# A change to a kernel

A Trainium2 kernel in raw Bass. Each change is traced through the code before it is run; then its result is given, and at the end why.

## The inputs

From the reference program:

~~~python
kernel_name = 'mk_adaln_d1_jaxref_r8_cde214'
_drawn_inputs = setup_inputs
def setup_inputs(seed: int=0):
    np.random.seed(seed)
    _w = jnp.asarray
    def _L0_attn_setup():
        import math
        import jax, jax.numpy as jnp
        import numpy as np
        N_HEADS = 16
        D_EMBED = 128
        key = jax.random.key(seed)
        ks = jax.random.split(key, 5)
        b, l, d = (2, 256, D_EMBED)
        return {'x': jax.random.normal(ks[0], (b, l, d), dtype=jnp.float32), 'w_in': jax.random.normal(ks[1], (3 * d, d), dtype=jnp.float32) * 0.02, 'b_in': jax.random.normal(ks[2], (3 * d,), dtype=jnp.float32) * 0.02, 'w_out': jax.random.normal(ks[3], (d, d), dtype=jnp.float32) * 0.02, 'b_out': jax.random.normal(ks[4], (d,), dtype=jnp.float32) * 0.02}
    _L0_attn_in = _L0_attn_setup()
    def _L0_ffn_setup():
        import jax, jax.numpy as jnp
        import numpy as np
        B, S, D, E, F = (2, 256, 128, 14, 256)
        key = jax.random.key(seed)
        k = jax.random.split(key, 4)
        h = jax.random.normal(k[0], (B, S, D), dtype=jnp.float32)
        router_w = jax.random.normal(k[1], (D, E), dtype=jnp.float32) * 0.02
        w1 = jax.random.uniform(k[2], (E, D, F), dtype=jnp.float32, minval=-1.0, maxval=1.0) * float(np.sqrt(6.0 / D))
        w2 = jax.random.uniform(k[3], (E, F, D), dtype=jnp.float32, minval=-1.0, maxval=1.0) * float(np.sqrt(6.0 / F))
        b1 = jnp.zeros((E, F), dtype=jnp.float32)
        b2 = jnp.zeros((E, D), dtype=jnp.float32)
        return {'h': h, 'router_w': router_w, 'w1': w1, 'b1': b1, 'w2': w2, 'b2': b2}
    _L0_ffn_in = _L0_ffn_setup()
    _L0_c = _w((lambda *s: np.random.randn(*s).astype(np.float32) * 0.05)(32, 128))
    _L0_wmod = _w((lambda *s: np.random.randn(*s).astype(np.float32) * 0.05)(128, 6 * 128) * 128 ** (-0.5))
    _d = {'L0_attn_x': _L0_attn_in['x'], 'L0_attn_w_in': _L0_attn_in['w_in'], 'L0_attn_b_in': _L0_attn_in['b_in'], 'L0_attn_w_out': _L0_attn_in['w_out'], 'L0_attn_b_out': _L0_attn_in['b_out'], 'L0_ffn_router_w': _L0_ffn_in['router_w'], 'L0_ffn_w1': _L0_ffn_in['w1'], 'L0_ffn_b1': _L0_ffn_in['b1'], 'L0_ffn_w2': _L0_ffn_in['w2'], 'L0_ffn_b2': _L0_ffn_in['b2'], 'L0_c': _L0_c, 'L0_wmod': _L0_wmod}
    _x0 = _d['L0_attn_x']
    _d['L0_attn_x'] = jax.random.normal(jax.random.fold_in(jax.random.key(seed), 1), (32, 256, 128), dtype=_x0.dtype)
    del _x0
    return _d
def setup_inputs(seed=0):
    import zlib
    import numpy as np
    out = dict(_drawn_inputs(seed))
    spreads = {'L0_ffn_b1': (0.0, 2.0), 'L0_ffn_b2': (0.0, 2.0)}
    factors = {'L0_attn_w_in': 4.175, 'L0_attn_b_in': 8.0, 'L0_attn_w_out': 4.152, 'L0_attn_b_out': 8.0}
    for name, (base, spread) in spreads.items():
        noise = np.random.default_rng([zlib.crc32(name.encode()), seed]).standard_normal(out[name].shape)
        drawn = base * np.exp(spread * noise) if base else spread * noise
        out[name] = jnp.asarray(drawn.astype(out[name].dtype))
    for name, factor in factors.items():
        out[name] = (out[name] * factor).astype(out[name].dtype)
    return out
~~~

## The kernel

This version passes the check below. Parts that the changes do not touch are left out, as marked.

~~~python
from contextlib import ExitStack
import concourse.bass as bass
from concourse import mybir
from concourse.alu_op_type import AluOpType as ALU
F32 = mybir.dt.float32
BF16 = mybir.dt.bfloat16
I32 = mybir.dt.int32
ACT = mybir.ActivationFunctionType
AX_X = mybir.AxisListType.X
ds = bass.ds
P = 128
D = 128
B = 32
L = 256
LT = L // P
T = B * LT
NTOK = B * L
H = 16
DH = D // H
E = 14
# ... lines 21 to 28 left out
Q_PART = [0, 1, 2, 0, 1, 0]
K_PART = [0, 0, 0, 1, 1, 2]
COMBOS = len(Q_PART)
ROWS = 8
ROOM = NTOK + P
PAD_AT = E * ROOM
H2, X2, GW, ID = 0, D, 2 * D, 3 * D
ROW = 3 * D + 1
NO_TOKEN = float(1 << 20)
SLOTS = 16
NT = T + E - 1
TURNS = NT // SLOTS
# ... lines 41 to 43 left out
X_CHUNKS = [(0, 1), (1, 2), (2, 4), (4, 8), (8, B)]
MODROWS = 5
MOD_GA, MOD_BIAS, MOD_SCALE, MOD_SHIFT, MOD_GB = range(MODROWS)
def need(eng, sem, value):
    if isinstance(value, int) and value <= 0:
        return
    eng.wait_ge(sem, value)
class Steps:
    def __init__(self, eng, sem, held):
        self.eng, self.sem, self.held, self.base, self.n = eng, sem, held, 0, 0
    def then(self, ins):
        self.after(self.did(ins))
# ... lines 56 to 59 left out
    def after(self, n, plain=False):
# ... lines 61 to 71 left out
class Batch:
    def __init__(self, i, k):
        self.i, self.k = i, k
        self.n = k if isinstance(i, int) and i == 0 else TURN * i + k
    def there(self):
        return not isinstance(self.n, int) or 0 <= self.n < B
    def ago(self, j):
        return Batch(self.i, self.k - j)
    def slot(self, ring):
        return self.k % ring
    def earlier(self, ring):
        assert TURN % ring == 0
        if isinstance(self.i, int) and self.i == 0:
            return self.k // ring
        return (TURN // ring) * self.i + self.k // ring
    def done(self, ahead=0):
        if isinstance(self.n, int):
            return min(self.n + 1 + ahead, B)
# ... lines 90 to 95 stand in the diff
    for k in range(PEELED):
        iteration(Batch(0, k))
    turns = (B - PEELED - 4) // TURN
    assert PEELED + 4 + TURN * turns == B
    if before_loop:
        before_loop()
    with eng.Fori(0, turns) as i:
        if steps:
            steps.enter(i, per_turn)
        for n in range(TURN):
            iteration(Batch(i, PEELED + n))
    if steps:
        steps.leave(turns)
    for k in range(PEELED + TURN * turns, B):
        iteration(Batch(0, k))
    drain()
def in_range(j):
    return not isinstance(j, int) or 0 <= j < NT
def over_tiles(eng, step, lag):
# ... lines 115 to 119 left out
    for j in range(TURNS * SLOTS, NT + lag):
        step(j, j % SLOTS, j // SLOTS)
def build_adaln_attention_moe(nc, x, w_qkv, b_qk, b_v, w_out, b_out, router_w, w1x, w2, b2, c_t, wmod,
                              ident, before, expert_row, first_row, tile_numbers, token_numbers, out):
    with ExitStack() as ctx:
        def sb(name, shape, dt=F32):
            return ctx.enter_context(nc.sbuf_tensor(name, shape, dt))
        def ps(name, shape, dt=F32):
            return ctx.enter_context(nc.psum_tensor(name, shape, dt))
        def sem(name):
            return ctx.enter_context(nc.semaphore(name))
        def dram(name, shape, dt=F32):
            return nc.dram_tensor(name, shape, dt, kind="Internal").ap()
        mod_rows = dram("mod_rows", (B, MODROWS * D))
        parts_dram = dram("parts_dram", (2, 2, 3, P, L), BF16)
        table = dram("table", (PAD_AT + P, ROW))
# ... lines 136 to 138 left out
        ident_s = sb("ident_s", [P, P])
# ... lines 140 to 147 left out
        b_out_s = sb("b_out_s", [B, D])
# ... lines 149 to 152 left out
        expert_s = sb("expert_s", [P, 3, E])
        c_s = sb("c_s", [P, B])
        silu_s = sb("silu_s", [P, 3, B])
        wmod_s = sb("wmod_s", [P, 6 * D])
        mod_s = sb("mod_s", [B, 6 * D])
        rows_out = sb("rows_out", [B, MODROWS, D])
        mod_tmp = sb("mod_tmp", [B, 3, 2 * D])
        shift_a = sb("shift_a", [P, B])
# ... lines 161 to 167 stand in the diff
        out_room = sb("out_room", [P, SLOTS, D])
        q_stack = [sb(f"q_stack{p}", [P, HALF, L], BF16) for p in range(2)]
        k_stack = [sb(f"k_stack{p}", [P, HALF, L], BF16) for p in range(2)]
        bn1 = sb("bn1", [P, LT, 6])
        bn2 = sb("bn2", [P, LT, 6])
# ... lines 173 to 177 left out
        h_t = [sb(f"h_t{r}", [P, L]) for r in range(TURN)]
# ... lines 179 to 186 left out
        mod_b = [sb(f"mod_b{r}", [P, MODROWS, D]) for r in range(TURN)]
# ... lines 188 to 194 left out
        exp_l = sb("exp_l", [P, LT, E])
# ... lines 196 to 200 left out
        place_i = [sb(f"place_i{r}", [P, LT], I32) for r in range(3)]
        next_row = sb("next_row", [P, E])
        token_id = sb("token_id", [P, LT], I32)
        count_f = sb("count_f", [P, 8, E])
        count_i = sb("count_i", [P, 2, E], I32)
# ... lines 206 to 218 stand in the diff
        hid = sb("hid", [P, BUFS, FH, P])
        y_biased_s = sb("y_biased_s", [P, 2, D])
        y_gated_s = sb("y_gated_s", [P, 2, D])
        out_s = [out_room[:, s, :] for s in range(SLOTS)]
        scores = ps("scores", [P, RING, 1024])
# ... lines 224 to 235 left out
        map_out = [side_a[0:1, n * NT:n * NT + NT] for n in range(2)]
# ... lines 237 to 244 left out
        x_loaded = [sem(f"x_loaded{n}") for n in range(len(X_CHUNKS))]
# ... lines 246 to 253 left out
        mod_b_loaded = [sem(f"mod_b_loaded{r}") for r in range(TURN)]
        pad_set = sem("pad_set")
        pad_stored = sem("pad_stored")
# ... lines 257 to 292 left out
        expl_ready = sem("expl_ready")
        hot_ready = sem("hot_ready")
        ranked = sem("ranked")
        counted = sem("counted")
        placed = sem("placed")
# ... lines 298 to 308 stand in the diff
        w1_ready = sem("w1_ready")
        hid_done = sem("hid_done")
        hid_ready = sem("hid_ready")
        y_done = sem("y_done")
        y_biased = sem("y_biased")
# ... lines 314 to 321 left out
        def load_many(eng, row, at, n, low, high):
            return nc.values_load_multi_w_load_instructions(
                row[0:1, ds(at, n)], (eng.engine,), min_val=low, max_val=high,
                skip_runtime_bounds_check_because="counts and experts are bounded by the shapes")[1]
        def split_by(eng, steps, b):
            eng.wait_ge(qk_ready, b.done())
# ... lines 328 to 330 left out
            steps.then(eng.tensor_copy(parts[:, p, :, 0, :], qk[:, :, :]))
            steps.then(eng.tensor_tensor(rest[:, :, :], qk[:, :, :], parts[:, p, :, 0, :], ALU.subtract))
            steps.plain()
            steps.then(eng.tensor_copy(parts[:, p, :, 1, :], rest[:, :, :]))
            eng.tensor_tensor(parts[:, p, :, 2, :], rest[:, :, :], parts[:, p, :, 1, :], ALU.subtract).then_inc(parts_ready, 1)
        def load_stacks_by(eng, p, sides):
            for side in sides:
                to, part_of = ((q_stack, Q_PART), (k_stack, K_PART))[side]
                for n, part in enumerate(part_of):
                    src = parts_dram[p, side, part].rearrange("(c g) t -> c (g t)", g=HALF)
                    eng.dma_start(to[p][n:P:ROWS, :, :].rearrange("c g t -> c (g t)"), src).then_inc(stacked[p], 16)
        @block.sync
        def _(sp):
            steps = Steps(sp, sp_held, sp_held)
            sp.dma_start(c_s[:, :], c_t).then_inc(c_loaded, 16)
            def load_x(n):
                t = slice(LT * X_CHUNKS[n][0], LT * X_CHUNKS[n][1])
                sp.dma_start(x_s[:, t, :], x_tiles[:, t, :]).then_inc(x_loaded[n], 16)
            load_x(0)
            sp.dma_start(w_qkv_s[:, :, :], w_qkv).then_inc(w_qk_loaded, 16)
            load_x(1)
            sp.dma_start(w_out_s[:, :], w_out).then_inc(w_in_loaded, 16)
            sp.dma_start(b_out_s[:, :], b_out.broadcast_to([B, D])).then_inc(w_in_loaded, 16)
            sp.dma_start(router_s[:, :], router_w).then_inc(w_in_loaded, 16)
            load_x(2)
            def store_parts(b):
                p = b.slot(2)
                sp.wait_ge(parts_ready, b.done())
                sp.dma_start(parts_dram[p].rearrange("q s r t -> r (q s) t"),
# ... lines 360 to 365 stand in the diff
            store_parts(Batch(0, 1))
            load_stacks_by(sp, 1, (0, 1))
            sp.wait_ge(mod_ready, 1)
# ... lines 369 to 374 stand in the diff
                if b.ago(-2).there():
# ... lines 376 to 391 stand in the diff
                need(sp, out_stored[s], 16 * turn)
                sp.dma_start(rows_in[s][:, :], table[ds(rows_of_turn[s], P), :]).then_inc(rows_loaded[s], 16)
            rows_of_turn = []
            over_tiles(sp, load, 0)
            for s in range(SLOTS):
                sp.wait_ge(out_stored[s], 16 * len(range(s, NT, SLOTS)))
        @block.gpsimd
        def _(pool):
# ... lines 400 to 405 left out
            pool.memset(pad_tile[:, 0:ID], 0.0).then_inc(pad_set, 1)
            pool.memset(pad_tile[:, ID:ROW].bitcast(I32), int(NO_TOKEN)).then_inc(pad_set, 1)
# ... lines 408 to 410 left out
            def mod_row(b, r):
                return mod_b[b.slot(TURN)][:, r:r + 1, :].broadcast_to([P, LT, D])
            def root(count):
                pool.wait_ge(stats, count)
                var = mv[:, :, :, 1:2].rearrange("p k t o -> p (k t o)")
                steps.then(pool.tensor_tensor(rstd[:, 0, :], var, eps_s[:, :], ALU.add))
                pool.tensor_tensor(rstd[:, 1, :], rstd[:, 0, :], minus_half[:, :], ALU.pow).then_inc(rstd_ready, 1)
            def normalise_x(b):
                x_b = x_s[:, ds(LT * b.n, LT), :]
                pool.tensor_tensor(centred1[:, :, :], x_b, mv[:, 0, :, 0:1].broadcast_to([P, LT, D]), ALU.subtract).then_inc(centred, 1)
                pool.wait_ge(rstd_ready, b.n + 1)
                pool.wait_ge(centred, b.done())
                root_of = rstd[:, 1, 0:LT].rearrange("p (t o) -> p t o", o=1).broadcast_to([P, LT, D])
                pool.tensor_tensor(xhat1[b.slot(2)][:, :, :], centred1[:, :, :], root_of, ALU.mult).then_inc(xhat1_ready, 1)
            def attention_rows(b):
                pool.wait_ge(inverted, b.done())
                need(pool, att_turned, b.n)
                def each_head(v):
                    return v.rearrange("p (n o) -> p n o", o=1).broadcast_to([P, LT * H, DH])
                pool.tensor_tensor(att[:, :, :].rearrange("p t (h d) -> p (t h) d", d=DH), each_head(exp_sum[:, b.slot(2), :]),
                                   each_head(inverse[:, :]), ALU.mult).then_inc(att_ready, 1)
            def gate(b):
                pool.wait_ge(mod_b_loaded[b.slot(TURN)], 16 * b.earlier(TURN) + 16)
                need(pool, projected, b.n)
                pool.tensor_tensor(w_gated[:, :], w_out_s[:, :], mod_b[b.slot(TURN)][:, MOD_GA, :], ALU.mult).then_inc(gated, 1)
            def add_bias(b):
                x_b = x_s[:, ds(LT * b.n, LT), :]
                pool.tensor_tensor(x_b, x_b, mod_row(b, MOD_BIAS), ALU.add).then_inc(biased, 1)
            def modulate2(b):
                pool.wait_ge(xhat2_ready, b.done())
                steps.then(pool.tensor_tensor(h_scaled[:, :, :], xhat2[:, :, :], mod_row(b, MOD_SCALE), ALU.mult))
# ... lines 442 to 448 stand in the diff
                                   batch_s[:, :].rearrange("p (t o) -> p t o", o=1), ALU.add)
                steps.then(pool.tensor_tensor(token_id[:, :], token_id[:, :], batch_s[:, :], ALU.add))
# ... lines 451 to 456 stand in the diff
                    pool.indirect_dma_start(table, bass.IndirectOffsetOnAxis(ap=place_i[r][:, t:t + 1], axis=0),
                                            rows[r][:, t, :], None).then_inc(scattered[r], 16)
            for n in range(3):
                root(n + 1)
                normalise_x(Batch(0, n))
            pool.wait_ge(w_in_loaded, 16 * LOADS_IN)
            def load_late(b):
                if b.n == 0:
                    t = slice(LT * X_CHUNKS[4][0], LT * X_CHUNKS[4][1])
                    pool.dma_start(x_s[:, t, :], x_tiles[:, t, :]).then_inc(x_loaded[4], 16)
                if b.n == 1:
                    pool.dma_start(w1x_s[:, :, :], w1x).then_inc(w_moe_loaded, 16)
                if b.n == 2:
# ... lines 470 to 477 stand in the diff
                root(b.n + 4)
                if b.ago(1).there():
                    attention_rows(b.ago(1))
                if b.ago(2).there():
                    modulate2(b.ago(2))
# ... lines 483 to 487 left out
                    add_bias(b.ago(1))
                if b.ago(-3).there():
                    normalise_x(b.ago(-3))
                if b.ago(3).there():
# ... lines 492 to 503 stand in the diff
                scatter(last)
            over_batches(pool, iteration, drain, steps, TURN * STEPS_POOL)
            def store(j, s, turn):
                pool.wait_ge(out_ready, j + 1)
                steps.plain()
                pool.indirect_dma_start(out_rows, bass.IndirectOffsetOnAxis(ap=rows_in[s][:, ID:ROW].bitcast(I32), axis=0),
# ... lines 510 to 512 left out
        def _(act):
# ... lines 514 to 517 left out
            act.dma_start(ident_s[:, :], ident).then_inc(w_qk_loaded, 16)
# ... lines 519 to 529 left out
            def take_att(b):
                act.wait_ge(att_turned, b.done())
                need(act, opt_t_ready, b.n)
                act.copy(att_t[:, :], att_p).then_inc(att_t_ready, 1)
            def router_exp(b):
                act.wait_ge(below_ready, b.done())
                act.activation(exp_l[:, :, :], below[:, :, :], ACT.Exp).then_inc(expl_ready, 1)
            def iteration(b):
# ... lines 538 to 541 left out
                    if i == 4 and b.ago(1).there():
                        take_att(b.ago(1))
            def drain():
                last = Batch(0, B - 1)
                router_exp(last.ago(2))
# ... lines 547 to 552 stand in the diff
            act.dma_start(before_f[:, :], before).then_inc(w_in_loaded, 16)
            act.dma_start(expert_s[:, :, :], expert_row.broadcast_to([P, 3 * E])).then_inc(w_in_loaded, 16)
            act.dma_start(tile_no[:, :], tile_numbers).then_inc(w_in_loaded, 16)
            act.dma_start(token_id[:, :], token_numbers).then_inc(w_in_loaded, 16)
            act.dma_start(next_row[:, :], first_row.broadcast_to([P, E])).then_inc(w_in_loaded, 16)
# ... lines 558 to 560 left out
            over_batches(act, iteration, drain)
            def gelu(j, s, turn):
# ... lines 563 to 566 left out
                if in_range(j - AT_W1):
# ... lines 568 to 570 left out
                    for f in range(FH):
                        last = act.activation(hid[:, k % BUFS, f, :], hidden[k % 2][:, f * P:f * P + P], ACT.Gelu,
# ... lines 573 to 576 left out
        def _(pe):
# ... lines 578 to 580 left out
            for n in range(2):
                last = pe.matmul(scores[:, 1, n * 512:n * 512 + B], wmod_s[:, n * D:n * D + D], silu, start=True, stop=True)
            last.then_inc(mod_done, 1)
            for n in range(2):
                last = pe.matmul(scores[0:B, 0, n * 512:n * 512 + 3 * D], silu, wmod_s[:, n * 3 * D:(n + 1) * 3 * D], start=True, stop=True)
            last.then_inc(mod_done, 1)
            def turn_x(b):
                pe.wait_ge(xhat1_ready, b.done())
                need(pe, h_ready, b.n)
                need(pe, x2_ready, b.n - 3)
                for t in range(LT):
                    last = pe.transpose(xhat_p[:, t * P:t * P + P], xhat1[b.slot(2)][:, t, :], ident_s[:, :])
                last.then_inc(xhat1_turned, 1)
            def project_q(b):
                pe.wait_ge(h_ready, b.done())
                need(pe, qk_ready, b.n)
                need(pe, counted, b.n - 4)
                pe.matmul(side_b[:, 0:L], w_qk_s[:, 0, :], h_t[b.slot(TURN)][:, :], start=True, stop=True)
            def project_k(b):
                pe.matmul(side_b[:, L:2 * L], w_qk_s[:, 1, :], h_t[b.slot(TURN)][:, :], start=True, stop=True).then_inc(qk_done, 1)
            def score(b, i):
# ... lines 602 to 606 left out
                for j in range(2):
                    for e in range(2):
                        r = slice(64 * e, 64 * e + 64)
                        at = e * 512 + j * L
                        last = pe.matmul(scores[:, c, at:at + L], q_stack[p][r, g + j, t * P:t * P + P],
                                         k_stack[p][r, g + j, :], start=True, stop=True)
                last.then_inc(scored, 1)
            def turn_att(b):
                pe.wait_ge(att_ready, b.done())
                pe.wait_ge(h_ready, b.done(3))
# ... lines 617 to 621 left out
            def project_v(b):
                pe.wait_ge(att_t_ready, b.done())
                pe.matmul(v_p, w_qkv_s[:, 2, :], h_t[b.slot(TURN)][:, :], start=True, stop=True).then_inc(v_done, 1)
            def project_out(b):
                pe.wait_ge(opt_t_ready, b.done())
                pe.wait_ge(gated, b.done())
# ... lines 628 to 630 left out
            def turn_h2(b):
                pe.wait_ge(h2_ready, b.done())
                pe.wait_ge(qk_ready, b.done(4))
                if not b.ago(-4).there():
                    need(pe, counted, b.n)
                for t in range(LT):
                    last = pe.transpose(h2_turn[:, t * P:t * P + P], rows[b.slot(3)][:, t, H2:H2 + D], ident_s[:, :])
                last.then_inc(h2_turned, 1)
            def route(b):
                pe.wait_ge(h2_t_ready, b.done())
                for t in range(LT):
                    last = pe.matmul(logit_p[:, t * E:t * E + E], h2_t[:, t * P:t * P + P], router_s[:, :], start=True, stop=True)
                last.then_inc(logits_done, 1)
            def rank(b):
                pe.wait_ge(hot_ready, b.done())
# ... lines 646 to 657 left out
            def iteration(b):
# ... lines 659 to 677 left out
                if b.ago(2).there():
                    turn_h2(b.ago(2))
                if b.ago(1).there():
                    project_v(b.ago(1))
                score(b, 7)
                if b.ago(2).there():
                    route(b.ago(2))
            def drain():
# ... lines 686 to 696 stand in the diff
                rank(last)
# ... lines 698 to 704 stand in the diff
            experts = []
            def tile(j, s, turn):
                if s == 0:
                    experts[:] = load_many(pe, expert_late, SLOTS * turn, SLOTS, 0, E - 1)
                if in_range(j):
                    pe.wait_ge(rows_loaded[s], 16 * turn + 16)
                    need(pe, x_t_ready, j - 1)
                    pe.transpose(turned[s % 2], rows_in[s][:, H2:H2 + D], ident_s[:, :]).then_inc(x_turned, 1)
# ... lines 713 to 721 left out
                if in_range(j - AT_W2):
# ... lines 723 to 725 left out
                    for f in range(FH):
                        last = pe.matmul(expert_out[k % 2], hid[:, k % BUFS, f, :], w2_s[:, ds(experts[s], 1), f, :],
# ... lines 728 to 731 left out
        def _(dve):
# ... lines 733 to 737 left out
            steps.then(dve.tensor_scalar(silu_s[:, 0, :], silu_s[:, 0, :], 1.0, None, ALU.add))
            steps.then(dve.reciprocal(silu_s[:, 1, :], silu_s[:, 0, :]))
            dve.tensor_tensor(silu_s[:, 2, :], c_s[:, :], silu_s[:, 1, :], ALU.mult).then_inc(silu_done, 1)
# ... lines 741 to 745 left out
            def x_row(b, t):
                return x_s[:, ds(LT * b.n + t, 1), :].rearrange("p t d -> p (t d)")
            def x2_row(b, t):
                return rows[b.slot(3)][:, t, X2:X2 + D]
            def stats_x(b):
                if isinstance(b.n, int):
                    dve.wait_ge(x_loaded[next(n for n, c in enumerate(X_CHUNKS) if c[0] <= b.n < c[1])], 16)
                sums_of_rows(lambda t: x_row(b, t), bn1, "x")
            def stats_x2(b):
                dve.wait_ge(x2_ready, b.done())
                steps.plain()
                sums_of_rows(lambda t: x2_row(b, t), bn2, "rows")
            def means(of_x, of_rows, taken=0):
                if of_x:
                    need(dve, xhat1_ready, taken)
                    steps.after(step["x"], plain=True)
                    for t in range(LT):
                        last = dve.bn_aggr(mv[:, 0, t, :], bn1[:, t, :])
                if of_rows:
                    steps.after(step["rows"], plain=True)
                    for t in range(LT):
                        last = dve.bn_aggr(mv[:, 1, t, :], bn2[:, t, :])
                last.then_inc(stats, 1)
            def normalise_x2(b, count):
                dve.wait_ge(rstd_ready, count)
                need(dve, h2_ready, b.n)
                for t in range(LT):
                    last = dve.tensor_scalar(xhat2[:, t, :], x2_row(b, t), mv[:, 1, t, 0:1], rstd[:, 1, LT + t:LT + t + 1],
                                             ALU.subtract, ALU.mult)
                last.then_inc(xhat2_ready, 1)
            def make_h(b):
                dve.wait_ge(xhat1_turned, b.done())
                dve.tensor_scalar(h_t[b.slot(TURN)][:, :], xhat_p, scale_a[:, ds(b.n, 1)], shift_a[:, ds(b.n, 1)],
                                  ALU.mult, ALU.add).then_inc(h_ready, 1)
            def take_qk(b):
                dve.wait_ge(qk_done, b.done())
                need(dve, parts_ready, b.n)
                dve.tensor_tensor(qk[:, :, :], side_b[:, :].rearrange("p (s t) -> p s t", s=2),
                                  b_qk_s[:, :].rearrange("p (s o) -> p s o", o=1).broadcast_to([P, 2, L]), ALU.add).then_inc(qk_ready, 1)
            def row_max(b, i):
                dve.wait_ge(scored, PAIRS * b.n + i + 1)
                t, g = i // 4, i % 4 * 2
                to = neg_max[:, b.slot(2), t * H:t * H + H].rearrange("p (e g) -> p e g", e=2)[:, :, g:g + 2]
                dve.tensor_reduce(to, scores[:, (PAIRS * b.k + i) % RING, :].rearrange("p (e j m) -> p e j m", e=2, j=2),
                                  AX_X, ALU.max, negate=True).then_inc(maxed, 1)
            def invert_sums(b):
                dve.wait_ge(exped, PAIRS * b.n + PAIRS)
                need(dve, att_ready, b.n)
                dve.reciprocal(inverse[:, :], exp_sum[:, b.slot(2), :]).then_inc(inverted, 1)
            def weigh_values(b):
                dve.wait_ge(v_done, b.done())
                dve.scalar_tensor_tensor(out=opt_t[:, :], in0=v_p, scalar=b_v_s[:, 0:1], in1=att_t[:, :],
                                         op0=ALU.add, op1=ALU.mult).then_inc(opt_t_ready, 1)
            def take_h2(b):
                dve.wait_ge(h2_turned, b.done())
                need(dve, logits_done, b.n)
                dve.tensor_copy(h2_t[:, :], h2_turn).then_inc(h2_t_ready, 1)
            def residual(b):
                dve.wait_ge(projected, b.done())
                dve.wait_ge(biased, b.done())
                r = b.slot(3)
                need(dve, scattered[r], 16 * LT * b.earlier(3))
                dve.tensor_tensor(rows[r][:, :, X2:X2 + D], x2_p.rearrange("p (t d) -> p t d", t=LT),
                                  x_s[:, ds(LT * b.n, LT), :], ALU.add).then_inc(x2_ready, 1)
# ... lines 810 to 814 left out
            def highest(b):
                dve.wait_ge(logits_done, b.done())
                step["top"] = steps.did(dve.tensor_reduce(top[:, :], logits, AX_X, ALU.max))
            def compare(b):
                steps.after(step["top"])
                dve.tensor_tensor(below[:, :, :], logits, bcast(top[:, :]), ALU.subtract).then_inc(below_ready, 1)
            def candidates(b):
                dve.wait_ge(below_ready, b.done())
# ... lines 823 to 830 left out
            def find_place(b):
                dve.wait_ge(ranked, b.done())
                step["place"] = steps.did(dve.tensor_tensor(place[:, 0], rank_p[:, 0:LT * E].rearrange("p (t e) -> p t e", t=LT),
                                                            per_tile(next_row[:, :]), ALU.add))
            def own_place(b):
                steps.after(step["place"])
                dve.tensor_tensor(next_row[:, :], next_row[:, :], total_p, ALU.add).then_inc(counted, 1)
                step["own"] = steps.did(dve.tensor_tensor(place[:, 1], place[:, 0], one_hot[:, 0:LT, :], ALU.mult))
            def note_place(b):
                steps.after(step["own"])
                dve.tensor_reduce(place_i[b.slot(3)][:, :], place[:, 1], AX_X, ALU.max).then_inc(placed, 1)
            def weigh(b):
                dve.wait_ge(expl_ready, b.done())
                step["weight"] = steps.did(dve.tensor_reduce(weight[:, 0, :], exp_l[:, :, :], AX_X, ALU.add))
            def invert_weight(b):
                steps.after(step["weight"])
                need(dve, weighted, b.n)
                dve.reciprocal(weight[:, 1, :], weight[:, 0, :]).then_inc(weighed, 1)
            stats_x(Batch(0, 0))
            means(True, False)
# ... lines 851 to 853 left out
            dve.tensor_scalar(b_qk_s[:, 0:1], b_qk_s[:, 0:1], SCALE, None, ALU.mult).then_inc(weights_scaled, 1)
            for n in range(2):
                dve.tensor_scalar(w_qk_s[:, n, :].rearrange("p (e d g) -> p e d g", e=2, d=DH),
                                  w_qkv_s[:, n, :].rearrange("p (e g d) -> p e d g", e=2, g=HALF),
                                  (SCALE, 1.0)[n], None, ALU.mult).then_inc(weights_scaled, 1)
            dve.wait_ge(weights_scaled, 3)
            dve.wait_ge(mod_done, 1)
            dve.tensor_copy(shift_a[:, :], scores[:, 1, 0:B])
            steps.then(dve.tensor_scalar(scale_a[:, :], scores[:, 1, 512:512 + B], 1.0, None, ALU.add))
            make_h(Batch(0, 0))
            stats_x(Batch(0, 1))
            means(True, False)
# ... lines 866 to 870 left out
            def take_mod():
                dve.wait_ge(mod_done, 2)
                for n in range(2):
                    dve.tensor_copy(mod_s[:, n * 3 * D:(n + 1) * 3 * D], scores[0:B, 0, n * 512:n * 512 + 3 * D]).then_inc(mod_taken, 1)
            def modulate():
                dve.wait_ge(mod_taken, 2)
                for n, chunk in enumerate((2, 5)):
                    g = mod_s[:, chunk * D:chunk * D + D]
                    w = slice(n * D, n * D + D)
                    steps.then(dve.tensor_scalar(mod_tmp[:, 0, w], g, 0.0, 2.0, ALU.is_ge, ALU.mult))
                    steps.then(dve.tensor_scalar(mod_tmp[:, 1, w], g, -1.0, None, ALU.mult))
                    steps.then(dve.tensor_tensor(mod_tmp[:, 2, w], mod_tmp[:, 1, w], g, ALU.max))
                    steps.then(dve.tensor_scalar(mod_tmp[:, 1, w], mod_tmp[:, 2, w], 0.25, None, ALU.max))
                    steps.then(dve.tensor_scalar(mod_tmp[:, 2, w], mod_tmp[:, 0, w], -1.0, None, ALU.add))
                    steps.then(dve.tensor_tensor(rows_out[:, (0, 4)[n], :], mod_tmp[:, 1, w], mod_tmp[:, 2, w], ALU.mult))
                dve.tensor_tensor(rows_out[:, 1, :], rows_out[:, 0, :], b_out_s[:, :], ALU.mult)
                dve.tensor_scalar(rows_out[:, 2, :], mod_s[:, 4 * D:5 * D], 1.0, None, ALU.add)
# ... lines 888 to 891 left out
            split_by(dve, steps, Batch(0, 1))
            stats_x(Batch(0, 2))
            means(True, False)
            dve.wait_ge(w_in_loaded, 16 * LOADS_IN)
            modulate()
# ... lines 897 to 902 stand in the diff
                if routed.there():
                    highest(routed)
                if fresh.there():
                    stats_x(fresh)
# ... lines 907 to 914 left out
                if norm.there():
                    residual(norm)
                    stats_x2(norm)
                row_max(b, 2)
                if fresh.there() or norm.there():
                    means(fresh.there(), norm.there(), b.n + 3)
# ... lines 921 to 927 left out
                if norm.there():
                    normalise_x2(norm, b.n + 4)
                if tail.there():
                    invert_sums(tail)
                if routed.there():
                    weigh(routed)
                    invert_weight(routed)
# ... lines 935 to 937 left out
                row_max(b, 5)
                row_max(b, 6)
                if norm.there():
                    take_h2(norm)
# ... lines 942 to 947 stand in the diff
                highest(routed)
                compare(routed)
                candidates(routed)
# ... lines 951 to 980 stand in the diff
                highest(last)
                compare(last)
# ... lines 983 to 1023 stand in the diff
            dve.tensor_scalar(tile_row[:, 0:NT], map_out[1], float(PAD_AT), None, ALU.add).then_inc(map_ready, 1)
            dve.wait_ge(map_ready, 1)
            dve.wait_ge(w_moe_loaded, 48)
            now, late = [], []
            def tile(j, s, turn):
                if s == 0:
                    now[:] = load_many(dve, expert_now, SLOTS * turn, SLOTS, 0, E - 1)
                    late[:] = load_many(dve, expert_late, SLOTS * turn, SLOTS, 0, E - 1)
                n, k = j - AT_W2, (s - AT_W2) % SLOTS
                if in_range(n):
                    dve.wait_ge(y_done, n + 1)
                    dve.tensor_tensor(y_biased_s[:, k % 2, :], expert_out[k % 2],
                                      b2_s[:, ds(late[s], 1), :].rearrange("p o d -> p (o d)"), ALU.add).then_inc(y_biased, 1)
                if in_range(j):
                    need(dve, hid_ready, j - BUFS + 1)
                    dve.tensor_copy(w1_e[:, s % BUFS, :], w1x_s[:, ds(now[s], 1), :].rearrange("p o f -> p (o f)")).then_inc(w1_ready, 1)
                if in_range(n):
                    dve.wait_ge(y_biased, n + 1)
                    dve.tensor_tensor(y_gated_s[:, k % 2, :], y_biased_s[:, k % 2, :], rows_in[k][:, GW:GW + D],
                                      ALU.mult).then_inc(y_gated, 1)
                n, k = j - AT_OUT, (s - AT_OUT) % SLOTS
                if in_range(n):
                    dve.wait_ge(y_gated, n + 1)
                    dve.tensor_tensor(out_s[k][:, :], y_gated_s[:, k % 2, :], rows_in[k][:, X2:X2 + D], ALU.add).then_inc(out_ready, 1)
            over_tiles(dve, tile, AT_OUT)
def _laid_out(inp):
# ... lines 1050 to 1055 left out
    arrays = {
# ... lines 1057 to 1070 left out
        "expert_row": np.concatenate([E - experts, experts, experts * ROOM]).astype(np.float32).reshape(1, 3 * E),
        "first_row": (experts * ROOM).astype(np.float32).reshape(1, E),
        "tile_numbers": np.stack([P * np.arange(NT) - PAD_AT, np.arange(NT)], axis=1).astype(np.float32),
# ... lines 1074 to 1090 left out
~~~

## The check

Each version is built for the chip and then run in the instruction-level simulator with its race detector on. The run must end, and the outputs must be finite and agree with the reference within bounds. A version can fail by a data race, a semaphore race, a deadlock, NaN or inf, wrong values, a read of memory that it has not written, or a refusal by the build. The simulator fills memory that was never written with NaN and refuses most reads of bytes that still belong to an earlier tile.

## Change 1, to the kernel above

~~~diff
--- before.py
+++ after.py
@@ -90,6 +90,7 @@
         return self.n + 1 + ahead
 PEELED = 4
 TURN = 6
+PADS_AT = [1, 2, 3]
 STEPS_POOL = 6
 STEPS_DVE = 8
 def over_batches(eng, iteration, drain, steps=None, per_turn=0, before_loop=None):
@@ -161,7 +162,7 @@
         scale_a = sb("scale_a", [P, B])
         minus_half = sb("minus_half", [P, 2 * LT])
         eps_s = sb("eps_s", [P, 2 * LT])
-        zero_s = sb("zero_s", [P, 2])
+        gelu_first = sb("gelu_first", [P, 2])
         batch_s = sb("batch_s", [P, LT], I32)
         pad_tile = sb("pad_tile", [P, ROW])
         x_s = sb("x_s", [P, T, D])
@@ -206,13 +207,15 @@
         tile_no = sb("tile_no", [NT, 2])
         x_room = x_s[:, :, :].rearrange("p t d -> p (t d)")
         in_expert = sb("in_expert", [NT, 3, E])
-        sums_of = sb("sums_of", [NT, 3, E])
-        map_p = sb("map_p", [NT, 3, E])
-        map_f = sb("map_f", [NT, 5])
+        below_it = sb("below_it", [NT, E, E])
+        tiles_below = sb("tiles_below", [NT, E, E])
+        sums_of = sb("sums_of", [NT, 4, E])
+        first_row_e = sb("first_row_e", [NT, E])
+        map_p = sb("map_p", [NT, 4, E])
+        map_f = sb("map_f", [NT, 8])
         expert_now = sb("expert_now", [1, (TURNS + 2) * SLOTS], I32)
         expert_late = sb("expert_late", [1, (TURNS + 2) * SLOTS], I32)
         tile_row = sb("tile_row", [1, (TURNS + 1) * SLOTS], I32)
-        end_row = sb("end_row", [1, 16], I32)
         rows_in = [x_room[:, s * ROW:s * ROW + ROW] for s in range(SLOTS)]
         x_t = sb("x_t", [P, BUFS, P])
         w1_e = sb("w1_e", [P, BUFS, W1X])
@@ -298,11 +301,9 @@
         weighed = sem("weighed")
         weighted = sem("weighted")
         scattered = [sem(f"scattered{r}") for r in range(3)]
-        ends_ready = sem("ends_ready")
         map_set = sem("map_set")
         map_turned = sem("map_turned")
         map_ready = sem("map_ready")
-        tails_padded = sem("tails_padded")
         rows_loaded = [sem(f"rows_loaded{s}") for s in range(SLOTS)]
         x_turned = sem("x_turned")
         x_t_ready = sem("x_t_ready")
@@ -360,6 +361,7 @@
                              parts[:, p].rearrange("r q s t -> r (q s) t")).then_inc(parts_stored, 16)
                 sp.wait_ge(parts_stored, 16 * b.n + 16)
                 steps.plain()
+            sp.wait_ge(pad_set, 2)
             sp.wait_ge(stacks_set, 4)
             store_parts(Batch(0, 0))
             load_stacks_by(sp, 0, (0,))
@@ -369,6 +371,14 @@
             sp.dma_start(mod_rows, rows_out[:, :, :].rearrange("b r d -> b (r d)")).then_inc(mod_stored, 16)
             load_x(3)
             sp.wait_ge(mod_stored, 16)
+            def pad_rows(e):
+                sp.dma_start(table[ds(ROOM * e, P), :], pad_tile[:, :]).then_inc(pad_stored, 16)
+            def pad_front(b):
+                if isinstance(b.n, int):
+                    if b.n in PADS_AT:
+                        pad_rows(E - PADS_AT.index(b.n))
+                elif (b.k - PEELED) % 2 == 0:
+                    pad_rows(TURN // 2 * b.i + (b.k - PEELED) // 2)
             def iteration(b):
                 r = b.slot(TURN)
                 sp.dma_start(mod_b[r][:, :, :], mod_rows[ds(b.n, 1), :].broadcast_to([P, MODROWS * D])).then_inc(mod_b_loaded[r], 16)
@@ -376,16 +386,12 @@
                     store_parts(b.ago(-2))
                     sp.wait_ge(scored, PAIRS * b.n + PAIRS)
                     load_stacks_by(sp, b.slot(2), (0, 1))
+                pad_front(b)
             over_batches(sp, iteration, lambda: None)
-            sp.wait_ge(ends_ready, 1)
-            sp.wait_ge(pad_stored, 16)
-            ends = load_many(sp, end_row, 0, E, 0, E * ROOM)
-            for e in range(E):
-                sp.dma_start(table[ds(ends[e], P), :], pad_tile[:, :]).then_inc(tails_padded, 16)
+            sp.wait_ge(pad_stored, 16 * (E + 1))
+            sp.wait_ge(map_ready, 1)
             for r in range(3):
                 sp.wait_ge(scattered[r], 16 * LT * len(range(r, B, 3)))
-            sp.wait_ge(tails_padded, 16 * E)
-            sp.wait_ge(map_ready, 1)
             def load(j, s, turn):
                 if s == 0:
                     rows_of_turn[:] = load_many(sp, tile_row, SLOTS * turn, SLOTS, 0, PAD_AT)
@@ -442,7 +448,6 @@
                 pool.tensor_tensor(rows[b.slot(3)][:, :, H2:H2 + D], h_scaled[:, :, :], mod_row(b, MOD_SHIFT),
                                    ALU.add).then_inc(h2_ready, 1)
             def scatter(b):
-                pool.wait_ge(placed, b.done())
                 pool.wait_ge(weighed, b.done())
                 r = b.slot(3)
                 pool.tensor_tensor(rows[r][:, :, ID:ROW].bitcast(I32), token_id[:, :].rearrange("p (t o) -> p t o", o=1),
@@ -451,6 +456,7 @@
                 pool.tensor_tensor(rows[r][:, :, GW:GW + D], mod_row(b, MOD_GB),
                                    weight[:, 1, :].rearrange("p (t o) -> p t o", o=1).broadcast_to([P, LT, D]),
                                    ALU.mult).then_inc(weighted, 1)
+                pool.wait_ge(placed, b.done())
                 pool.wait_ge(weighted, b.done())
                 steps.plain()
                 for t in range(LT):
@@ -470,8 +476,6 @@
                     pool.dma_start(w2_s[:, :, :, :], w2).then_inc(w_moe_loaded, 16)
                 if b.n == 3:
                     pool.dma_start(b2_s[:, :, :], b2.broadcast_to([P, E * D])).then_inc(w_moe_loaded, 16)
-                    pool.wait_ge(pad_set, 2)
-                    pool.dma_start(table[PAD_AT:PAD_AT + P, :], pad_tile[:, :]).then_inc(pad_stored, 16)
             def iteration(b):
                 if isinstance(b.n, int):
                     load_late(b)
@@ -492,12 +496,12 @@
                     scatter(b.ago(3))
             def drain():
                 last = Batch(0, B - 1)
+                root(B + 4)
+                modulate2(last.ago(1))
                 attention_rows(last)
                 gate(last)
                 add_bias(last)
-                root(B + 4)
                 scatter(last.ago(2))
-                modulate2(last.ago(1))
                 root(B + 5)
                 modulate2(last)
                 scatter(last.ago(1))
@@ -547,6 +551,8 @@
                 take_att(last)
                 router_exp(last.ago(1))
                 router_exp(last)
+                act.wait_ge(expl_ready, B)
+                act.activation(gelu_first[:, :], exp_l[:, 0, 0:2], ACT.Gelu)
             act.wait_ge(b_qk_turned, 32)
             act.dma_start(b_qk_s[:, :], b_qk_dram).then_inc(w_qk_loaded, 16)
             act.dma_start(b_v_s[:, :], b_v.rearrange("o d -> d o")).then_inc(w_qk_loaded, 16)
@@ -686,11 +692,11 @@
                 last = Batch(0, B - 1)
                 project_out(last.ago(1))
                 rank(last.ago(2))
+                turn_h2(last.ago(1))
                 turn_att(last)
+                route(last.ago(1))
                 project_v(last)
-                turn_h2(last.ago(1))
                 project_out(last)
-                route(last.ago(1))
                 rank(last.ago(1))
                 turn_h2(last)
                 route(last)
@@ -698,7 +704,7 @@
             over_batches(pe, iteration, drain)
             pe.wait_ge(map_set, 1)
             for n in range(2):
-                last = pe.matmul(map_out[n], map_f[:, 3 + n:4 + n], ident_s[0:NT, 0:NT], start=True, stop=True)
+                last = pe.matmul(map_out[n], map_f[:, 6 + n:7 + n], ident_s[0:NT, 0:NT], start=True, stop=True)
             last.then_inc(map_turned, 1)
             pe.wait_ge(map_ready, 1)
             pe.wait_ge(w_moe_loaded, 48)
@@ -897,6 +903,17 @@
             dve.wait_ge(xhat1_ready, 3)
             steps.plain()
             dve.tensor_copy(before_s[:, :], before_f[:, :])
+            def prepare_map():
+                dve.tensor_scalar(next_row[:, :], next_row[:, :], float(P), None, ALU.add)
+                e_row = expert_s[0:NT, 1, :]
+                of_e = e_row.rearrange("p (e o) -> p e o", o=1).broadcast_to([NT, E, E])
+                than_e = e_row.rearrange("p (o e) -> p o e", o=1).broadcast_to([NT, E, E])
+                dve.tensor_tensor(below_it[:, :, :], of_e, than_e, ALU.is_gt)
+                dve.tensor_scalar(first_row_e[:, :], expert_s[0:NT, 2, :], float(P), None, ALU.add)
+                dve.memset(sums_of[:, 0, :], 1.0)
+                steps.then(dve.tensor_copy(sums_of[:, 1, :], e_row))
+                for v in (expert_now, expert_late, tile_row):
+                    steps.then(dve.memset(v[:, :], 0))
             def iteration(b):
                 ahead, fresh = b.ago(-2), b.ago(-3)
                 tail, norm, routed = b.ago(1), b.ago(2), b.ago(3)
@@ -942,6 +959,9 @@
                 if tail.there():
                     weigh_values(tail)
                 row_max(b, 7)
+            def before_loop():
+                dve.wait_ge(x_loaded[4], 16)
+                prepare_map()
             def drain():
                 last = Batch(0, B - 1)
                 routed = last.ago(2)
@@ -951,30 +971,30 @@
                 choose(routed)
                 mark(routed)
                 norm = last.ago(1)
-                invert_sums(last)
                 residual(norm)
                 stats_x2(norm)
                 means(False, True)
                 find_place(routed)
                 own_place(routed)
                 note_place(routed)
+                normalise_x2(norm, B + 4)
+                invert_sums(last)
                 weigh(routed)
                 invert_weight(routed)
-                normalise_x2(norm, B + 4)
+                take_h2(norm)
                 weigh_values(last)
-                take_h2(norm)
-                residual(last)
-                stats_x2(last)
-                means(False, True)
                 highest(norm)
                 compare(norm)
                 candidates(norm)
                 choose(norm)
                 mark(norm)
-                normalise_x2(last, B + 5)
+                residual(last)
+                stats_x2(last)
+                means(False, True)
                 find_place(norm)
                 own_place(norm)
                 note_place(norm)
+                normalise_x2(last, B + 5)
                 weigh(norm)
                 invert_weight(norm)
                 take_h2(last)
@@ -983,41 +1003,34 @@
                 candidates(last)
                 choose(last)
                 mark(last)
+                weigh(last)
+                invert_weight(last)
                 find_place(last)
                 own_place(last)
                 note_place(last)
-                weigh(last)
-                invert_weight(last)
-            over_batches(dve, iteration, drain, steps, TURN * STEPS_DVE, lambda: dve.wait_ge(x_loaded[4], 16))
+            over_batches(dve, iteration, drain, steps, TURN * STEPS_DVE, before_loop)
             first_e = expert_s[:, 2, :]
             dve.wait_ge(counted, B)
-            dve.tensor_copy(end_row[:, 0:E], next_row[0:1, :]).then_inc(ends_ready, 1)
-            steps.then(dve.tensor_tensor(count_f[:, 0, :], next_row[:, :], first_e, ALU.subtract))
-            steps.then(dve.tensor_scalar(count_i[:, 0, :], count_f[:, 0, :], float(P - 1), None, ALU.add))
+            steps.then(dve.scalar_tensor_tensor(out=count_i[:, 0, :], in0=next_row[:, :], scalar=float(P - 1 - P), in1=first_e,
+                                                op0=ALU.add, op1=ALU.subtract))
             steps.then(dve.tensor_scalar(count_i[:, 1, :], count_i[:, 0, :], P.bit_length() - 1, None, ALU.arith_shift_right))
-            steps.then(dve.tensor_copy(count_f[:, 2, :], count_i[:, 1, :]))
-            at, shift = 2, 1
-            while shift < E:
-                to = {2: 3, 3: 4, 4: 3}[at]
-                dve.tensor_copy(count_f[:, to, 0:shift], count_f[:, at, 0:shift])
-                steps.then(dve.tensor_tensor(count_f[:, to, shift:E], count_f[:, at, shift:E], count_f[:, at, 0:E - shift], ALU.add))
-                at, shift = to, 2 * shift
-            steps.then(dve.tensor_tensor(count_f[:, 5, :], count_f[:, at, :], count_f[:, 2, :], ALU.subtract))
-            steps.then(dve.tensor_scalar(count_f[:, 6, :], count_f[:, 5, :], -float(P), None, ALU.mult))
-            dve.tensor_tensor(sums_of[:, 2, :], count_f[0:NT, 6, :], first_e[0:NT], ALU.add)
-            dve.memset(sums_of[:, 0, :], 1.0)
-            dve.tensor_copy(sums_of[:, 1, :], expert_s[0:NT, 1, :])
-            tile = tile_no[:, 1:2].broadcast_to([NT, E])
-            dve.tensor_tensor(in_expert[:, 0, :], tile, count_f[0:NT, 5, :], ALU.is_ge)
-            steps.then(dve.tensor_tensor(in_expert[:, 1, :], tile, count_f[0:NT, at, :], ALU.is_ge))
+            steps.then(dve.tensor_copy(count_f[:, 0, :], count_i[:, 1, :]))
+            dve.tensor_scalar(sums_of[:, 3, :], next_row[0:NT, :], -float(P + PAD_AT), None, ALU.add)
+            tiles = count_f[0:NT, 0, :].rearrange("p (o e) -> p o e", o=1).broadcast_to([NT, E, E])
+            steps.then(dve.tensor_tensor(tiles_below[:, :, :], below_it[:, :, :], tiles, ALU.mult))
+            steps.then(dve.tensor_reduce(count_f[0:NT, 1, :], tiles_below[:, :, :], AX_X, ALU.add))
+            steps.then(dve.tensor_tensor(count_f[0:NT, 2, :], count_f[0:NT, 1, :], count_f[0:NT, 0, :], ALU.add))
+            dve.scalar_tensor_tensor(out=sums_of[:, 2, :], in0=count_f[0:NT, 1, :], scalar=-float(P), in1=first_row_e[:, :],
+                                     op0=ALU.mult, op1=ALU.add)
+            tile = tile_no[:, 1:2].rearrange("p (a o) -> p a o", o=1).broadcast_to([NT, 2, E])
+            steps.then(dve.tensor_tensor(in_expert[:, 0:2, :], tile, count_f[0:NT, 1:3, :], ALU.is_ge))
             steps.then(dve.tensor_tensor(in_expert[:, 2, :], in_expert[:, 0, :], in_expert[:, 1, :], ALU.subtract))
-            steps.then(dve.tensor_tensor(map_p[:, :, :], in_expert[:, 2:3, :].broadcast_to([NT, 3, E]), sums_of[:, :, :], ALU.mult))
-            steps.then(dve.tensor_reduce(map_f[:, 0:3], map_p[:, :, :], AX_X, ALU.add))
-            dve.tensor_copy(map_f[:, 3:4], map_f[:, 1:2])
-            steps.then(dve.tensor_tensor(map_p[:, 0, 0:1], tile_no[:, 0:1], map_f[:, 0:1], ALU.mult))
-            dve.tensor_tensor(map_f[:, 4:5], map_p[:, 0, 0:1], map_f[:, 2:3], ALU.add).then_inc(map_set, 1)
-            for v in (expert_now, expert_late, tile_row):
-                steps.then(dve.memset(v[:, :], 0))
+            steps.then(dve.tensor_tensor(map_p[:, :, :], in_expert[:, 2:3, :].broadcast_to([NT, 4, E]), sums_of[:, :, :], ALU.mult))
+            steps.then(dve.tensor_reduce(map_f[:, 0:4], map_p[:, :, :], AX_X, ALU.add))
+            dve.tensor_copy(map_f[:, 6:7], map_f[:, 1:2])
+            steps.then(dve.scalar_tensor_tensor(out=map_f[:, 4:5], in0=map_f[:, 0:1], scalar=tile_no[:, 0:1], in1=map_f[:, 2:3],
+                                                op0=ALU.mult, op1=ALU.add))
+            dve.tensor_tensor(map_f[:, 7:8], map_f[:, 4:5], map_f[:, 3:4], ALU.min).then_inc(map_set, 1)
             dve.wait_ge(map_turned, 1)
             dve.tensor_copy(expert_now[:, 0:NT], map_out[0])
             dve.tensor_copy(expert_late[:, AT_W2:NT + AT_W2], map_out[0])
~~~

### Trace

1. Hunks in order.
- Constants: `PADS_AT` is added.
- Buffers: `zero_s` becomes `gelu_first`. `below_it`, `tiles_below` and `first_row_e` are new. `sums_of` and `map_p` grow to 4 rows and `map_f` to 8 columns. `end_row` goes.
- Semaphores: `ends_ready` and `tails_padded` go.
- sync: it waits `pad_set` 2. `pad_front` writes pads during the batches, in place of the tail pads. The final waits become `pad_stored` and `map_ready`.
- gpsimd: the `placed` wait moves later in `scatter`, the `PAD_AT` pad store goes, and the drain is reordered.
- scalar: an early Gelu on `exp_l`.
- tensor: drain reorder, and the map matmul reads columns 6 and 7.
- vector: `prepare_map` runs through `before_loop`, the drain is reordered, and the map arithmetic is rewritten.

2. Pad counts. `PADS_AT.index` gives experts 14, 13, 12 at b = 1, 2, 3. There are (32-4-4)/6 = 4 turns. In a turn, k = 4, 6, 8 give 3i+0, 3i+1, 3i+2, which is 0..2 on the first, 6..8 on the third and 9..11 on the last. The tail b = 28..31 gives none. That is 15 stores and 240 increments, equal to `16 * (E + 1)`. ROOM = 8320, and pad_rows(14) begins at 116480 = PAD_AT, so it ends exactly at the table's end.

3. Does `pad_tile` exist before its store? The two pad memsets each raise `pad_set`, and sync waits for 2 before its first batch. The removed pool wait guarded only the removed store.

4. Intended layout. Rows e*8320..+127 are pads and tokens start at e*8320+128. The map computes `next_row - 1 - first_e` = count+127, shifts by 7, and gets ceil(count/128). `below_it` is 1 where e > e', so the reduce gives an exclusive prefix, and count_f[2] an inclusive one. Row 3 of `sums_of` is end-128-PAD_AT, and row 2 is first+128-128*prefix. The minimum selects a final tile that ends at the last token. Inactive tiles get min(0,0), then PAD_AT. The arithmetic fits the layout, and all integers are below 2^24.

5. Operands. `scalar_tensor_tensor` takes SBUF inputs starting at partition 0; `tile_no[:, 0:1]` is a [NT,1] scalar. map_f columns 6 and 7 are both written before `map_set`. Column 5 is unread. The full-width access `below_it` is [77,14,14], 784 bytes per partition, so growth is small.

6. When is P added to `next_row`? The only line is `dve.tensor_scalar(next_row[:, :], next_row[:, :], float(P), None, ALU.add)` in `prepare_map`, called only from `before_loop`. `over_batches` first runs `for k in range(PEELED): iteration(Batch(0, k))`, k = 0..3, and then `before_loop()`. The loaded value is still `"first_row": (experts * ROOM)`.

7. Is a batch placed before that? The lines of the iteration that call `find_place` are left out, but a count decides it. `dve.wait_ge(counted, B)` requires 32 `own_place` calls. The drain prints three (batches 29, 30, 31). The other 29 must come from iterations 0..31. Loop and tail hold 24+4 = 28 iterations. With one call per iteration, at least one lies among the peeled ones. The `routed = b.ago(3)` pattern puts it at k = 3, batch 0. This agrees with the printed `weigh(routed)` in the iteration, the pool's `scatter(b.ago(3))`, and drains that begin at `last.ago(2)` on vector, tensor and gpsimd.

8. Consequence, with c0 the batch 0 tokens of expert e. `find_place` for batch 0 uses next_row = e*8320, so those tokens go to rows e*8320+0..c0-1. Afterwards next_row = e*8320+c0, and `prepare_map` makes it e*8320+c0+128. Batches 1..31 start there. The final value is e*8320+128+count, so the map looks normal. Tiles of an expert with count at least 128 start at e*8320+128. Rows 128..128+c0-1, for c0 up to 128, are written by nobody: pads end at 127 and later tokens begin at 128+c0. For larger c0 there are still 128 unwritten rows.

9. Can anything fill that gap? Tail pads are removed, the other pad is at PAD_AT, and scatter writes only placed rows. So the load of `rows_in[s]` reads never-written DRAM rows, filled with NaN. `rows_in[s]` is what `pe.transpose(turned[s % 2], rows_in[s][:, H2:H2 + D], ...)` and the expert calculation read, on the way to `y_gated_s` and `out_s`. Batch 0 tokens are also missed by full-size experts, or replaced by pads. NaN on the way is therefore certain on every schedule where an expert has at least 128 tokens and any from batch 0; 8192 tokens over 14 experts force a large expert, and typical routing gives it some of batch 0's 256 tokens.

10. Is there also a race on `table`? Batch 0's scatter into e*8320..+c0-1 overlaps `pad_rows(e)`. Sync waits for scores and parts, not `scattered`, before the pads. Nothing orders these writes; the Trainium skill says DMAs are ordered only by completion semaphores. Whether the detector resolves indirect row addresses cannot be read here.

11. Overlapping final tiles also store the same tokens twice through indirect DMAs. The printed store waits `out_ready`, not the neighbour's `out_stored`; lines 510-512 are left out. The duplicated values should be equal, so numerically this is benign, though again an unordered indirect write.

12. Drain orders. Vector does residual(30), take_h2(30), highest(30); tensor does turn_h2(30), route(30) earlier than project_v(31). Vector's `take_h2(norm)` precedes `weigh_values(last)`, which matches. Gpsimd puts root(B+4) and modulate2(30) first, needing stats that vector makes before invert_sums. Then attention_rows(31) follows invert_sums. No cycle appears. Removing `ends_ready` leaves no waiter.

13. Early Gelu reads `exp_l` after `expl_ready` B, and its output has no reader. The later `placed` wait still precedes the indirect DMA that uses `place_i`.

14. Weighing. The late P offset follows from printed counts and leaves unwritten rows inside every large expert's tile range. The likely first report is NaN when those rows are loaded. A reported data race on the indirect writes is the rival, as is a label of unwritten read. The forecast is NaN.

Verdict before the run: it produces NaN or inf (chance of passing: 6 in 100).

### Result

The version failed with a data race.

~~~text
RaceCondition: Single-core race (core 0)
WRITE(table) without proper synchronization with prior op WRITE(table) that updates pad_stored to 32, but this WRITE only waited on pad_stored >= 16. Both are SDMA packets (numbered per (queue, engine) ring, over the whole run, in the order their producers registered them): prior is packets on HWDGE queue of SP (qSPDynamicHW) engines 0,1,2,3,4,5,6,7,8,9,10,11,12,13,14,15 (#73 on engine 0); current is packet #4 on SWDGE queue 0 (qPoolDynamic) engine 0: different DMA queues, and nothing but a waited semaphore orders packets across queues. Remedy: wait the earlier DMA's semaphore before issuing t [cut]
Prior Instruction I-147 :  SP DMACopy out=[dt.float32@table_set+41641600:[[385, 128], [1, 385]]] in=[dt.float32@pad_tile_set:[[385, 128], [1, 385]]] queue=qSPDynamicHW mode=Copy oob_is_err=True cce_op=AluOpType.bypass single_packet=False ant_dge_precooked=True  update:S[pad_stored]+=16
Current Instruction I-982 :  PL DMACopy out=[dt.float32@table_set:[[385, 116608], [1, 385]]] in=[dt.float32@rows0_set:[[770, 128], [1, 385]], dt.int32@place_i0_set:[[2, 128], [1, 1]], R[Pool_last_index_980]] queue=qPoolDynamic mode=Copy oob_is_err=True cce_op=AluOpType.bypass single_packet=False ant_dge_precooked=False  update:S[scattered0]+=16
~~~

## Trying a fix

Steps 6 to 10 hold: prior I-147 writes row 41641600/385 = 108160 = 13*8320 (`pad_rows(13)`, `pad_stored` 32), where current I-982 likely scatters batch 0. The message is cut. The host must supply P before every placement. Step 11's unordered duplicate stores need waits too.

~~~diff
--- before.py
+++ after.py
@@ -510,4 +510,5 @@
             def store(j, s, turn):
                 pool.wait_ge(out_ready, j + 1)
+                need(pool, out_stored[(s - 1) % SLOTS], 16 * turn + (16 if s else 0))
                 steps.plain()
                 pool.indirect_dma_start(out_rows, bass.IndirectOffsetOnAxis(ap=rows_in[s][:, ID:ROW].bitcast(I32), axis=0),
@@ -905,5 +906,4 @@
             dve.tensor_copy(before_s[:, :], before_f[:, :])
             def prepare_map():
-                dve.tensor_scalar(next_row[:, :], next_row[:, :], float(P), None, ALU.add)
                 e_row = expert_s[0:NT, 1, :]
                 of_e = e_row.rearrange("p (e o) -> p e o", o=1).broadcast_to([NT, E, E])
@@ -1083,5 +1083,5 @@
         "before": np.triu(np.ones((P, P)), 1).astype(np.float32),
         "expert_row": np.concatenate([E - experts, experts, experts * ROOM]).astype(np.float32).reshape(1, 3 * E),
-        "first_row": (experts * ROOM).astype(np.float32).reshape(1, E),
+        "first_row": (experts * ROOM + P).astype(np.float32).reshape(1, E),
         "tile_numbers": np.stack([P * np.arange(NT) - PAD_AT, np.arange(NT)], axis=1).astype(np.float32),
         "token_numbers": np.arange(-L, 0, dtype=np.int32).reshape(LT, P).T,
~~~

Every batch now starts at e*8320+128, so scatters and pads touch disjoint rows and the gap disappears; the final count is unchanged. The old kernel's tail pads also ran beside pending scatters, which suggests that real rows are compared. Each output store now waits for the preceding one, whose increment is already issued, so no cycle arises. Left-out lines in `over_tiles` and the store, or another race in the reordered drains, remain the risk. Chance of passing: 66 in 100.

The patched version passed the check.

The run confirms that P in `first_row` before every placement lets pads and scatters stay unordered. That cures the fault, though the patched version was not run on a chip. "Every batch now starts at e*8320+128" is false: batch 0 does, and later batches follow it. The chain of `out_stored` waits was not tested alone; it orders all neighbouring tiles, where at most tiles of one expert overlap, and gives up the overlap of stores.

## Why change 1 failed

Two DMAs on different queues that do not both transpose need a waited completion semaphore only where their bytes meet and at least one of them writes; the Trainium skill's page "DMA: Bandwidth & Descriptors" leaves the order between them to that semaphore. Here the missing order was a symptom, and the misplaced rows were the fault. The passing run bears this out: it adds no printed wait of Pool on `pad_stored`, and the pads still run beside the batches.

Before the change, place alone kept the writes apart. Tokens began at `experts * ROOM`, the tail pads went to `ends[e]`, just past each expert's last token, and one pad stood at `PAD_AT`. Sync did not wait for `scattered` before the tail pads either. The change moved the pads to the front of each expert's room, and the offset that should have moved the tokens behind them came after the peeled batches.

A wait on all pads before the first scatter would deadlock: `residual` of batch 3 waits for batch 0's scatter, `turn_x` of batch 7 waits for that residual through `x2_ready`, and sync stores most pads only after the parts of batch 7. Even with all pads stored earlier, such a wait would leave batch 0's tokens outside the tiles that the map describes. A chip would be harmed (not run): a pad can overwrite tokens, and the misplaced rows leave unwritten gaps in any order.

The trace in hindsight. Step 10 found the right pair of stores, "Nothing orders these writes", and then set it aside because the detector's view of indirect addresses "cannot be read here". It had just derived a true overlap of rows. Its sentence is also too wide: it holds for the reported pad of expert 13, but by the chain from `residual` of batch 3 to `store_parts` of batch 7 the pads of experts 1 to 11 come after batch 0's scatter and always overwrite the tokens that it put in their rows. The fix's opening, which says that steps 6 to 10 hold, is wrong by as much. Step 14 ranked NaN first, although batch 0's scatter runs in the peeled batches and the gap rows are loaded only after all 32. The order of events was not applied to the ranking.

Steps 6 to 8 recount correctly. The NaN that they lead to was not seen, because the race stopped the check. Step 2's 15 stores and 240 are right too.

Step 11's overlapping last tiles come from `ALU.min`. The patched version keeps them and orders their stores, so the run does not show whether the check would have objected to them unordered.

To carry over. When pad stores move to another queue, an earlier time and new rows, check that the row offset is added before the first place is computed, so that pads and tokens never share a row; if they can, the scattering engine must wait for the pads. Rank an unordered overlap in the first batches ahead of NaN that is read only after the last.
